# A change to a kernel

A Trainium2 kernel in Tile for eight cores. Each change is traced through the code before it is run; then its result is given, and at the end why.

## The inputs

From the reference program:

~~~python
kernel_name = 'mk_macaron_d1_jaxref_r4_f77b80'
~~~

The reference program's inputs, by name, type and shape, before any split over the cores:

~~~text
L0_attn_x: bfloat16 [2, 4096, 256]
L0_attn_Wq: bfloat16 [256, 256]
L0_attn_bq: bfloat16 [256]
L0_attn_Wk: bfloat16 [256, 256]
L0_attn_bk: bfloat16 [256]
L0_attn_Wv: bfloat16 [256, 256]
L0_attn_bv: bfloat16 [256]
L0_attn_Wo: bfloat16 [256, 256]
L0_attn_bo: bfloat16 [256]
L0_ffn_mix_kernel: bfloat16 [3, 256]
L0_ffn_W1: bfloat16 [9, 256, 64]
L0_ffn_b1: bfloat16 [9, 64]
L0_ffn_W2: bfloat16 [9, 64, 256]
L0_ffn_b2: bfloat16 [9, 256]
L0_ffn_Wo1: bfloat16 [256, 64]
L0_ffn_bo1: bfloat16 [64]
L0_ffn_Wo2: bfloat16 [64, 9]
L0_ffn_bo2: bfloat16 [9]
L0_ffn_gamma: bfloat16 [256]
L0_ffn_beta: bfloat16 [256]
~~~

## The kernel

This version passes the check below. Lines that stand in the diff are not repeated here, as marked.

~~~python
import concourse.bass as bass
from concourse import mybir
from concourse.libnrt import PhysicalAddress, get_dma_mask_from_physical, logical_to_physical_core_id
BF = mybir.dt.bfloat16
F32 = mybir.dt.float32
F16 = mybir.dt.float16
I32 = mybir.dt.int32
ACT = mybir.ActivationFunctionType
# ... lines 9 to 15 stand in the diff
    lg = arm.logical
    return logical_to_physical_core_id(lg - lg % 8 + dst_rank, 0, trn_type="TRN2")
def _masks(arm, ranks, n=4):
    taken = 0
    res = []
    for rk in ranks:
        pd = _peer(arm, rk)
        free = get_dma_mask_from_physical(arm.pa.phys, pd) & ~taken
        m = [e for e in range(16) if free >> e & 1][:n]
        assert len(m) == n, (rk, m)
        mask = sum(1 << e for e in m)
        taken |= mask
        res.append((mask, PhysicalAddress.from_phys(pd)))
    return res
# ... lines 30 to 52 stand in the diff
    D = nc.sync
    def ct(shape, dt, name):
        return cst.tile(shape, dt, name=name)
    warm = ct([1, 1], F32, "warm")
    V.memset(warm[:], 0.0)
    S.activation(warm[:], warm[:], ACT.Tanh)
    pid = nc.partition_id()
    b = (pid >> 2).with_bounds(min_val=0, max_val=1)
    r = (pid & 3).with_bounds(min_val=0, max_val=3)
    xsb = ct([128, 8, 256], BF, "xsb")
    xv = x[:, :, :].rearrange("b (j r p) d -> p b j r d", r=4, p=128)
    hx = ct([16, 256], BF, "hx")
    xc = x[:, :, :].rearrange("b (c q) d -> (b c) q d", q=512)
    def load_x(lo, hi):
        D.dma_start(out=xsb[:, lo:hi, :], in_=xv[:, bass.ds(b, 1), lo:hi, bass.ds(r, 1), :])
    kmb = ct([128, 3, 2], BF, "kmb")
    w1 = ct([128, 2, 640], BF, "w1")
    wo2b = ct([65, 9], BF, "wo2b")
    bo1b = ct([64, 1], BF, "bo1b")
    w2 = ct([128, 5, 256], BF, "w2")
    b1b = ct([128, 5], BF, "b1b")
    b2b = ct([9, 256], BF, "b2b")
    gb = ct([128, 2, 256], BF, "gb")
    bob = ct([128, 256], BF, "bob")
    wq = ct([128, 2, 256], BF, "wq")
    wkx = ct([128, 2, 257], BF, "wkx")
    bqb = ct([128, 2], BF, "bqb")
    wv = ct([128, 2, 256], BF, "wv")
    wo = ct([128, 2, 256], BF, "wo")
    bvb = ct([128, 2], BF, "bvb")
    A = nc.scalar
    W1 = ins["L0_ffn_W1"]
    W2 = ins["L0_ffn_W2"]
    B1i = ins["L0_ffn_b1"]
    bc = lambda t: t.rearrange("(o d) -> o d", o=1).broadcast_to([128, 256])
    A.dma_start(out=kmb[:], in_=ins["L0_ffn_mix_kernel"].rearrange("t (h f) -> f t h", h=2))
    load_x(0, 2)
    A.dma_start(out=w1[:, :, 512:576], in_=ins["L0_ffn_Wo1"].rearrange("(h f) m -> f h m", h=2))
    A.dma_start(out=w1[:, :, 576:640], in_=W1[8].rearrange("(h f) m -> f h m", h=2))
    for h in range(2):
        A.dma_start(out=w1[:, h, 0:512].rearrange("f (p m) -> f p m", p=8), in_=W1[0:8, h * 128:(h + 1) * 128, :].rearrange("p f m -> f p m"))
    ql = ((r * 128 + 511) & 511).with_bounds(min_val=0, max_val=511)
    qr = ((r * 128 + 128) & 511).with_bounds(min_val=0, max_val=511)
    c0 = b * 8
    cl = (c0 + ((r + 3) >> 2)).with_bounds(min_val=0, max_val=9)
    cr = (c0 + ((r + 1) >> 2)).with_bounds(min_val=0, max_val=9)
    D.dma_start(out=hx[1:8, :], in_=xc[bass.ds(cl, 7), bass.ds(ql, 1), :])
    D.dma_start(out=hx[8:15, :], in_=xc[bass.ds(cr, 7), bass.ds(qr, 1), :])
    D.dma_start(out=hx[0:1, :], in_=xc[bass.ds(c0, 1), bass.ds(ql, 1), :])
    D.dma_start(out=hx[15:16, :], in_=xc[bass.ds(c0 + 7, 1), bass.ds(qr, 1), :])
    D.dma_start(out=bo1b[:], in_=ins["L0_ffn_bo1"].rearrange("(m o) -> m o", o=1))
    D.dma_start(out=wo2b[0:64, :], in_=ins["L0_ffn_Wo2"][:, :])
    D.dma_start(out=wo2b[64:65, :], in_=ins["L0_ffn_bo2"].rearrange("(o p) -> o p", o=1))
    load_x(2, 4)
    D.dma_start(out=w2[:, 0:4, :], in_=W2[0:8].rearrange("(c t) m d -> (t m) c d", t=2))
    D.dma_start(out=w2[64:128, 4, :], in_=W2[8])
    load_x(4, 8)
    D.dma_start(out=b1b[0:64, 0:4], in_=B1i[0:8].rearrange("(c t) m -> t m c", t=2)[0])
    D.dma_start(out=b1b[64:128, 0:4], in_=B1i[0:8].rearrange("(c t) m -> t m c", t=2)[1])
    D.dma_start(out=b1b[64:128, 4:5], in_=B1i[8:9].rearrange("p m -> m p"))
    D.dma_start(out=b2b[:], in_=ins["L0_ffn_b2"][:, :])
    D.dma_start(out=gb[:, 0, :], in_=bc(ins["L0_ffn_gamma"]))
    D.dma_start(out=gb[:, 1, :], in_=bc(ins["L0_ffn_beta"]))
    D.dma_start(out=wv[:], in_=ins["L0_attn_Wv"].rearrange("(h k) e -> k h e", h=2))
    D.dma_start(out=wo[:], in_=ins["L0_attn_Wo"].rearrange("(h k) e -> k h e", h=2))
    D.dma_start(out=wq[:], in_=ins["L0_attn_Wq"].rearrange("(h k) e -> k h e", h=2))
    D.dma_start(out=wkx[:, :, 0:256], in_=ins["L0_attn_Wk"].rearrange("(h k) e -> k h e", h=2))
    D.dma_start(out=wkx[:, :, 256:257], in_=ins["L0_attn_bk"].rearrange("(h k o) -> k h o", h=2, o=1))
    D.dma_start(out=bqb[:], in_=ins["L0_attn_bq"].rearrange("(h k) -> k h", h=2))
    D.dma_start(out=bvb[:], in_=ins["L0_attn_bv"].rearrange("(h k) -> k h", h=2))
    D.dma_start(out=bob[:], in_=bc(ins["L0_attn_bo"]))
    onb = ct([128, 128], BF, "onb")
    V.memset(onb[:], 1.0)
    idb = ct([128, 128], BF, "idb")
    idh = ct([128, 128], F16, "idh")
    G.affine_select(out=idb[:], in_=onb[:], pattern=[[-1, 128]], compare_op=OP.is_equal, fill=0.0, base=0, channel_multiplier=1)
    V.tensor_copy(idh[:], idb[:])
    mhalf = ct([128, 8], F32, "mhalf")
    V.memset(mhalf[:], -0.5)
    vt = ct([16, 4], F32, "vt")
    V.memset(vt[:], 1.0)
    G.affine_select(out=vt[:], in_=vt[:], pattern=[[100, 4]], compare_op=OP.not_equal, fill=0.0, base=0, channel_multiplier=1)
    G.affine_select(out=vt[:], in_=vt[:], pattern=[[100, 4]], compare_op=OP.not_equal, fill=0.0, base=-315, channel_multiplier=1)
    valid = ct([16, 1], F32, "valid")
    V.tensor_copy(valid[:], vt[:, bass.ds(r, 1)])
    ramp = ct([128, 9], F32, "ramp")
    for p in range(9):
        V.memset(ramp[:, p:p + 1], 9.0 - p)
    kmf = ct([128, 6], F32, "kmf")
    V.tensor_copy(kmf[:], kmb[:].rearrange("f t h -> f (t h)"))
# ... lines 143 to 154 stand in the diff
    bh = ct([128, 256], F32, "bh")
    xT = ct([128, 2, 8, 130], F16, "xT")
    xT2 = ct([128, 2, 8, 130], F16, "xT2")
    hL = ct([128, 9, 2], F16, "hL")
# ... lines 159 to 165 stand in the diff
    rall = ct([128, 8, 8], F32, "rall")
# ... lines 167 to 183 stand in the diff
        V.memset(stair[:], 1.0)
        G.affine_select(out=stair[:], in_=stair[:], pattern=[[1, 896]], compare_op=OP.is_ge, fill=0.0, base=-384, channel_multiplier=-1)
        for kt in range(4):
            G.tensor_copy(msk[:, kt, :], stair[:, bass.ds((r + (3 - kt)) * 128, 128)])
    def pt(shape, dt=F32, name="w"):
        return psw.tile(shape, dt, name=name, tag="w")
    def ln_stats(srcs, parts, name, plus=0.0):
        n = len(srcs)
        mv = wk.tile([128, n, 2], F32, name=name + "mv", tag="mv", bufs=16)
        for i, s in enumerate(srcs):
            st = wk.tile([128, 6], F32, name=name + "st", tag="st", bufs=16)
            V.bn_stats(st[:parts], s)
            V.bn_aggr(mv[:parts, i, :], st[:parts])
        rs = wk.tile([128, n], F32, name=name + "rs", tag="rs", bufs=16)
        V.tensor_scalar(rs[:parts], mv[:parts, :, 1], EPS, None, op0=OP.add)
        G.tensor_tensor(rs[:parts], rs[:parts], mhalf[:parts, :n], op=OP.pow)
        if plus is None:
            return rs, mv
        nb = wk.tile([128, n], F32, name=name + "nb", tag="nb", bufs=16)
        V.scalar_tensor_tensor(nb[:parts], mv[:parts, :, 0], -1.0, rs[:parts], op0=OP.mult, op1=OP.mult)
        if plus:
            V.tensor_scalar(nb[:parts], nb[:parts], plus, None, op0=OP.add)
        return rs, nb
    def halo1():
        rs, nb = ln_stats([hx[:]], 16, "h")
        xlh = wk.tile([16, 256], F16, name="xlh", tag="xlh")
        V.tensor_scalar(nb[:16], nb[:16], valid[:], None, op0=OP.mult)
        V.tensor_scalar(rs[:16], rs[:16], valid[:], None, op0=OP.mult)
        G.tensor_scalar(xlh[:], hx[:], rs[:16, 0:1], nb[:16, 0:1], op0=OP.mult, op1=OP.add)
        ph = pt([128, 2, 16], F16, "ph")
        for h in range(2):
            T.transpose(ph[:, h, :], xlh[:, h * 128:(h + 1) * 128], idh[:16, :16])
# ... lines 216 to 301 stand in the diff
    cst_row = ct([128, 256], F32, "crow")
    def fold0():
        bsm = ct([9, 256], F32, "bsm")
        B1 = ct([128, 45], BF, "B1")
        V.memset(B1[:], 0.0)
        V.tensor_copy(B1[0:64, 0:44:11], b1b[0:64, 0:4])
        V.tensor_copy(B1[64:128, 1:45:11], b1b[64:128, 0:4])
        V.tensor_copy(B1[64:128, 44:45], b1b[64:128, 4:5])
        pb = pt([9, 256], F32, "pb")
        for c in range(5):
# ... lines 312 to 318 stand in the diff
        pw = pt([128, 2, 2, 128], BF, "pw")
        for v in range(2):
            for d in range(2):
                T.transpose(pw[:, v, d, :], wo[:, d, v * 128:(v + 1) * 128], idb[:])
        woT = ct([128, 2, 256], BF, "woT")
        S.copy(woT[:], pw[:].rearrange("p v d c -> p v (d c)"))
        pv = pt([128, 2, 256], F32, "pv")
        for e in range(2):
# ... lines 327 to 333 stand in the diff
        for v in range(2):
            T.matmul(pr[:], lhsT=bvb[:, v:v + 1].broadcast_to([128, 128]), rhs=woT[:, v, :], start=v == 0, stop=False)
# ... lines 336 to 342 stand in the diff
            for k in range(2):
                T.matmul(pa[:], lhsT=wq[:, k, e * 128:(e + 1) * 128], rhs=wkx[:, k, :], start=k == 0, stop=k == 1)
            V.tensor_reduce(sA[:, e:e + 1], pa[:, 0:256], axis=AX.X, op=OP.add)
# ... lines 346 to 352 stand in the diff
        V.memset(onf[:], 1.0)
        V.tensor_reduce(rk[:], wkx[:, :, 0:256], axis=AX.X, op=OP.add)
        V.tensor_tensor(rk[:], wkx[:, :, 256], rk[:], op=OP.subtract)
        V.tensor_tensor(gk[:], rk[:], bqb[:], op=OP.mult)
        pq = pt([128, 8], F32, "pq")
        for k in range(2):
            T.matmul(pq[:, 0:1], lhsT=onf[:], rhs=gk[:, k:k + 1], start=k == 0, stop=k == 1)
        for d in range(2):
            for k in range(2):
                T.matmul(pq[:, 1 + d:2 + d], lhsT=wkx[:, k, d * 128:(d + 1) * 128], rhs=bqb[:, k:k + 1], start=k == 0, stop=k == 1)
            for k in range(2):
                T.matmul(pq[:, 3 + d:4 + d], lhsT=Aw[:, k, d * 128:(d + 1) * 128], rhs=onb[:, 0:1], start=k == 0, stop=k == 1)
        g0 = ct([128, 1], F32, "g0")
        V.tensor_scalar(g0[:], pq[:, 0:1], 1.0 / 256, None, op0=OP.mult)
# ... lines 367 to 523 stand in the diff
        V.tensor_scalar(ok[:], rall[:].rearrange("p r j -> p (r j)"), 1e-30, None, op0=OP.is_gt)
        V.tensor_reduce(okm[:], ok[:], axis=AX.X, op=OP.min)
        pf = pt([1, 1], F32, "pf")
        T.matmul(pf[:], lhsT=okm[:], rhs=onb[:, 0:1], start=True, stop=True)
        fl = ct([1, 1], I32, "fl")
        V.tensor_copy(fl[:], pf[:])
# ... lines 530 to 545 stand in the diff
                nb = (b * 4 + ((r + off) & 3)).with_bounds(min_val=0, max_val=7)
# ... lines 547 to 558 stand in the diff
    p = pt([128, 4, 128], BF, "pmq")
    for kt in range(4):
        T.transpose(p[:, kt, :], msk[:, kt, :], idb[:])
    V.tensor_copy(mq[:], p[:])
    def scores(j, u):
# ... lines 564 to 570 stand in the diff
            V.tensor_tensor(a[:], a[:], mq[:].rearrange("p k q -> p (k q)"), op=OP.mult)
        return a
    for j in range(8):
        nm = wk.tile([128, 9], F32, name="nm", tag="nm")
        for u in range(j + 1):
            a = scores(j, u)
            V.tensor_reduce(nm[:, u:u + 1], a[:], axis=AX.X, op=OP.max)
        V.tensor_reduce(nm[:, 8:9], nm[:, 0:j + 1], axis=AX.X, op=OP.max)
        V.tensor_scalar(nm[:, 8:9], nm[:, 8:9], -1.0, None, op0=OP.mult)
        O = pso.tile([128, 257], F32, name="O", tag="O")
        for u in range(j + 1):
            a = scores(j, u)
            P = ppool.tile([128, 512], BF, name="P", tag="P")
            S.activation(P[:], a[:], ACT.Exp, bias=nm[:, 8:9])
            if u == j:
                V.tensor_tensor(P[:], P[:], mq[:].rearrange("p k q -> p (k q)"), op=OP.mult)
            pp = pt([128, 4, 128], BF, "pp")
            for n in range(4):
                T.transpose(pp[:, n, :], P[:, n * 128:(n + 1) * 128], idb[:])
            PT = ppool.tile([128, 4, 128], BF, name="PT", tag="PT", bufs=2)
            V.tensor_copy(PT[:], pp[:])
            for n in range(4):
                T.matmul(O[:], lhsT=PT[:, n, :], rhs=vslice(4 * u + n), start=u == 0 and n == 0, stop=u == j and n == 3)
        rl = wk.tile([128, 1], F32, name="rl", tag="rl")
        V.reciprocal(rl[:], O[:, 256:257])
        V.scalar_tensor_tensor(x2[:, j, :], O[:, 0:256], rl[:], x1[:, j, :], op0=OP.mult, op1=OP.add)
~~~

## The check

Each version is built for the chip and then run in the instruction-level simulator with its race detector on. The run must end, and the outputs must be finite and agree with the reference within bounds. A version can fail by a data race, a semaphore race, a deadlock, NaN or inf, wrong values, a read of memory that it has not written, or a refusal by the build. The simulator fills memory that was never written with NaN and refuses most reads of bytes that still belong to an earlier tile. Tile gives a tile its slot at its first write; tiles of one tag take their slots in the order in which the code first writes them, while other ready work may be reordered; a deadlock over slots is found when the kernel is built.

## Change 1, to the kernel above

~~~diff
--- before.py
+++ after.py
@@ -9,7 +9,7 @@
 OP = mybir.AluOpType
 AX = mybir.AxisListType
 EPS = 1e-5
-LCOL = 512 + 2 * 257
+LCOL = 256 + 257
 def input_shard_spec():
     return {}
 def _peer(arm, dst_rank):
@@ -30,23 +30,26 @@
 def kernel(tc, ins, outs):
     nc = tc.nc
     with tc.sbuf_pool(name="cst", bufs=1) as cst, \
-            tc.sbuf_pool(name="wk", bufs=3) as wk, \
+            tc.sbuf_pool(name="wk", bufs=4) as wk, \
             tc.sbuf_pool(name="pp", bufs=4) as ppool, \
             tc.psum_pool(name="ps", bufs=4) as psw, \
-            tc.psum_pool(name="po", bufs=2) as pso:
+            tc.psum_pool(name="po", bufs=1) as pso:
         _body(tc, nc, ins, outs[0], cst, wk, ppool, psw, pso)
 def _merge(items):
     import heapq
     q = []
-    for n, (start, pace, gen) in enumerate(items):
-        heapq.heappush(q, (start, n, pace, gen))
+    for n, (start, gen) in enumerate(items):
+        heapq.heappush(q, (start, n, gen))
     while q:
-        t, n, pace, gen = heapq.heappop(q)
+        t, n, gen = heapq.heappop(q)
         try:
-            next(gen)
+            d = next(gen)
         except StopIteration:
             continue
-        heapq.heappush(q, (t + pace, n, pace, gen))
+        heapq.heappush(q, (t + (1.0 if d is None else d), n, gen))
+def _drain(gen):
+    for _ in gen:
+        pass
 def _body(tc, nc, ins, out, cst, wk, ppool, psw, pso):
     x = ins["L0_attn_x"]
     V, S, G, T = nc.vector, nc.scalar, nc.gpsimd, nc.tensor
@@ -143,12 +146,12 @@
     dg = ct([128, 6, 128], BF, "dg")
     for i in range(6):
         V.tensor_scalar(dg[:, i, :], idb[:], kmf[:, i:i + 1], None, op0=OP.mult)
-    t32 = [ct([128, 256], F32, f"t32{i}") for i in range(2)]
-    hkb = [ct([128, 2, 640], BF, f"hkb{i}") for i in range(2)]
-    for i in range(2):
+    t32 = [ct([128, 128], F32, f"t32{i}") for i in range(4)]
+    hkb = [ct([128, 640], BF, f"hkb{i}") for i in range(4)]
+    for i in range(4):
         V.memset(t32[i][64:128, :], 0.0)
         V.memset(t32[i][64:65, :], 1.0)
-        V.memset(hkb[i][:, :, 512:576], 0.0)
+        V.memset(hkb[i][:, 512:576], 0.0)
     wo2 = ct([128, 9], F32, "wo2")
     bo1 = ct([64, 1], F32, "bo1")
     gh = ct([128, 256], BF, "gh")
@@ -159,7 +162,7 @@
     hR = ct([128, 9, 2], F16, "hR")
     V.memset(hL[:], 0.0)
     V.memset(hR[:], 0.0)
-    edge = [ct([128, 2, 2, 2], F16, f"edge{g}") for g in range(4)]
+    edge = [ct([128, 2, 2], F16, f"edge{g}") for g in range(8)]
     x1 = ct([128, 8, 256], F32, "x1")
     x2 = ct([128, 8, 256], F32, "x2")
     rla = ct([128, 8], F32, "rla")
@@ -167,17 +170,20 @@
     stair = ct([128, 896], BF, "stair")
     msk = ct([128, 4, 128], BF, "msk")
     eall = ct([128, 8, 32], F16, "eall")
-    mine = [ct([128, LCOL], BF, f"mine{i}") for i in range(4)]
-    every = [ct([128, 4, LCOL], BF, f"every{i}") for i in range(4)]
-    qT = [ct([128, 2, 256], BF, f"qT{i}") for i in range(4)]
-    osb = [ct([128, 2, 256], BF, f"osb{i}") for i in range(4)]
-    orx = [ct([128, 8, 512], BF, f"orx{i}") for i in range(4)]
-    orx2 = [nc.dram_tensor(f"orx2_{i}", [128, 8, 512], BF) for i in range(4)]
+    mine = [ct([128, LCOL], BF, f"mine{i}") for i in range(8)]
+    every = [ct([128, 4, LCOL], BF, f"every{i}") for i in range(8)]
+    qT = [ct([128, 2, 128], BF, f"qT{i}") for i in range(8)]
+    osb = [ct([128, 256], BF, f"osb{i}") for i in range(8)]
+    orx = [ct([128, 8, 256], BF, f"orx{i}") for i in range(8)]
+    orx2 = [nc.dram_tensor(f"orx2_{i}", [128, 8, 256], BF) for i in range(8)]
+    crowR = ct([128, 256], BF, "crowR")
     def consts2():
         V.memset(w2[0:64, 4, :], 0.0)
-        for g in range(4):
-            V.memset(mine[g][:, 512:].rearrange("p (s c) -> p s c", s=2)[:, :, 256:257], 1.0)
+        V.memset(crowR[:], 0.0)
+        for g in range(8):
+            V.memset(mine[g][:, 512:513], 1.0)
         V.memset(wo2[:], 0.0)
+    def consts2b():
         V.tensor_copy(wo2[0:65, :], wo2b[:])
         V.tensor_copy(bo1[:], bo1b[:])
     def consts3():
@@ -216,86 +222,72 @@
         V.tensor_copy(xT[:, :, :, 0], ph[:, :, 0:8])
         V.tensor_copy(xT[:, :, :, 129], ph[:, :, 8:16])
     xlns = {}
-    def ffn_a(g, src, xTt, which):
-        rs, nb = ln_stats([src(2 * g + i) for i in range(2)], 128, f"a{which}")
-        xln = wk.tile([128, 2, 256], F16, name="xln", tag=f"xln{min(which, 2)}", bufs=4)
-        for i in range(2):
-            G.tensor_scalar(xln[:, i, :], src(2 * g + i), rs[:, i:i + 1], nb[:, i:i + 1], op0=OP.mult, op1=OP.add)
-        xlns[which, g] = xln
-        yield
-        p = pt([128, 2, 2, 128], F16, "ptr")
+    def ffn_a(j, src, which):
+        rs, nb = ln_stats([src], 128, f"a{which}")
+        yield 0.9
+        xln = wk.tile([128, 256], F16, name="xln", tag=f"xln{min(which, 2)}", bufs=8)
+        G.tensor_scalar(xln[:], src, rs[:, 0:1], nb[:, 0:1], op0=OP.mult, op1=OP.add)
+        xlns[which, j] = xln
+    def ffn_t(j, xTt, which):
+        xln = xlns[which, j]
+        p = pt([128, 2, 128], F16, "ptr")
         for h in range(2):
-            for i in range(2):
-                T.transpose(p[:, h, i, :], xln[:, i, h * 128:(h + 1) * 128], idh[:])
-        S.copy(xTt[:, :, 2 * g:2 * g + 2, 1:129], p[:])
+            T.transpose(p[:, h, :], xln[:, h * 128:(h + 1) * 128], idh[:])
+        S.copy(xTt[:, :, j, 1:129], p[:])
         if which >= 2:
-            V.tensor_copy(edge[g][:].rearrange("p e s h -> p h s e"), p[:, :, :, 0:128:127])
-    def ffn_b(g, xTt, which, fin):
-        par = g % 2
-        xln = xlns[which, g]
-        pm = pt([128, 2, 256], F32, "pm")
+            V.tensor_copy(edge[j][:].rearrange("p e h -> p h e"), p[:, :, 0:128:127])
+    def ffn_b(j, xTt, which, src, dst):
+        par = j % 4
+        xln = xlns[which, j]
+        pm = pt([128, 2, 128], F32, "pm")
         for h in range(2):
             for t in range(3):
-                T.matmul(pm[:, h, :], lhsT=dg[:, t * 2 + h, :], rhs=xTt[:, h, 2 * g:2 * g + 2, t:t + 128], start=t == 0, stop=t == 2)
-        xm = wk.tile([128, 2, 256], F16, name="xm", tag="xm")
+                T.matmul(pm[:, h, :], lhsT=dg[:, t * 2 + h, :], rhs=xTt[:, h, j, t:t + 128], start=t == 0, stop=t == 2)
+        xm = wk.tile([128, 2, 128], F16, name="xm", tag="xm")
         S.copy(xm[:], pm[:])
-        yield
+        yield 1.2
         p4 = pt([128, 512], F32, "p4")
         for h in range(2):
-            T.matmul(p4[:, 0:256], lhsT=w1[:, h, 512:640], rhs=xm[:, h, :], start=h == 0, stop=h == 1)
-        S.activation(t32[par][0:64, :], p4[0:64, 0:256], ACT.Tanh, bias=bo1[:])
-        p8 = p4[:, 288:416].rearrange("p (i c) -> p i c", i=2)
-        hs = []
-        for i in range(2):
-            hp = pt([128, 512], F32, "hp")
-            hs.append(hp)
-            for h in range(2):
-                T.matmul(hp[:], lhsT=xm[:, h, i * 128:(i + 1) * 128], rhs=w1[:, h, 0:512], start=h == 0, stop=h == 1)
-        for i in range(2):
-            for h in range(2):
-                T.matmul(p8[:, i, :], lhsT=xm[:, h, i * 128:(i + 1) * 128], rhs=w1[:, h, 576:640], start=h == 0, stop=h == 1)
-        for i in range(2):
-            T.matmul(p4[:, 256 + 16 * i:265 + 16 * i], lhsT=t32[par][:, i * 128:(i + 1) * 128], rhs=wo2[:], start=True, stop=True)
-        sc = p4[:, 256:288].rearrange("p (i c) -> p i c", i=2)[:, :, 0:9]
-        yield
-        mx = wk.tile([128, 2], F32, name="mx", tag="mx", bufs=6)
-        eq = wk.tile([128, 2, 9], F32, name="eq", tag="eq", bufs=6)
-        V.tensor_reduce(mx[:], sc, axis=AX.X, op=OP.max)
-        for i in range(2):
-            V.scalar_tensor_tensor(eq[:, i, :], sc[:, i, :], mx[:, i:i + 1], ramp[:], op0=OP.is_equal, op1=OP.mult)
-        mx2 = wk.tile([128, 2], F32, name="mx2", tag="mx2", bufs=6)
-        V.tensor_reduce(mx2[:], eq[:], axis=AX.X, op=OP.max)
+            T.matmul(p4[:, 0:128], lhsT=w1[:, h, 512:640], rhs=xm[:, h, :], start=h == 0, stop=h == 1)
+        S.activation(t32[par][0:64, :], p4[0:64, 0:128], ACT.Tanh, bias=bo1[:])
+        xb = wk.tile([128, 256], F32, name="xb", tag="xb")
+        G.tensor_tensor(xb[:], src, bh[:], op=OP.add)
+        yield 0.9
+        sc = p4[:, 128:137]
+        T.matmul(sc, lhsT=t32[par][:], rhs=wo2[:], start=True, stop=True)
+        p8 = p4[:, 144:208]
+        for h in range(2):
+            T.matmul(p8, lhsT=xm[:, h, :], rhs=w1[:, h, 576:640], start=h == 0, stop=h == 1)
+        hp = psw.tile([128, 512], F32, name="hp", tag="s", bufs=3)
+        for h in range(2):
+            T.matmul(hp[:], lhsT=xm[:, h, :], rhs=w1[:, h, 0:512], start=h == 0, stop=h == 1)
+        mx = wk.tile([128, 2], F32, name="mx", tag="mx")
+        eq = wk.tile([128, 9], F32, name="eq", tag="eq")
+        V.tensor_reduce(mx[:, 0:1], sc, axis=AX.X, op=OP.max)
+        V.scalar_tensor_tensor(eq[:], sc, mx[:, 0:1], ramp[:], op0=OP.is_equal, op1=OP.mult)
+        V.tensor_reduce(mx[:, 1:2], eq[:], axis=AX.X, op=OP.max)
         hk = hkb[par]
-        V.tensor_tensor(hk[:, :, 512:521], eq[:], mx2[:].unsqueeze(2).broadcast_to([128, 2, 9]), op=OP.is_equal)
-        V.tensor_tensor(hk[:, :, 576:640], p8, hk[:, :, 520:521].broadcast_to([128, 2, 64]), op=OP.mult)
-        for i in range(2):
-            V.tensor_tensor(hk[:, i, 0:512].rearrange("p (c m) -> p c m", c=8), hs[i][:].rearrange("p (c m) -> p c m", c=8),
-                            hk[:, i, 512:520].unsqueeze(2).broadcast_to([128, 8, 64]), op=OP.mult)
-        yield
-        hm = wk.tile([128, 2, 5, 128], BF, name="hm", tag="hm", bufs=2)
-        for i in range(2):
-            pk = pt([128, 5, 128], BF, "pk")
-            for c in range(5):
-                T.transpose(pk[:, c, :], hk[:, i, c * 128:(c + 1) * 128], idb[:])
-            S.copy(hm[:, i], pk[:])
-        yield
-        pc = pt([128, 2, 256], F32, "pc")
-        for i in range(2):
-            T.matmul(pc[:, i, :], lhsT=idh[:], rhs=xln[:, i, :], start=True, stop=False)
-            for c in range(5):
-                T.matmul(pc[:, i, :], lhsT=hm[:, i, c, :], rhs=w2[:, c, :], start=False, stop=c == 4)
-        rs, mv = ln_stats([pc[:, i, :] for i in range(2)], 128, f"b{which}", None)
-        t2 = wk.tile([128, 2, 256], F32, name="t2", tag="t2")
-        for i in range(2):
-            V.scalar_tensor_tensor(t2[:, i, :], pc[:, i, :], mv[:, i, 0:1], gh[:], op0=OP.subtract, op1=OP.mult)
-        yield
-        for i in range(2):
-            xb = wk.tile([128, 256], F32, name="xb", tag="xb")
-            src, dst = fin(2 * g + i)
-            G.tensor_tensor(xb[:], src, bh[:], op=OP.add)
-            V.scalar_tensor_tensor(dst, t2[:, i, :], rs[:, i:i + 1], xb[:], op0=OP.mult, op1=OP.add)
-    fin1 = lambda j: (xsb[:, j, :], x1[:, j, :])
-    fin2 = lambda j: (x2[:, j, :], osb[j // 2][:, j % 2, :])
+        V.tensor_scalar(hk[:, 512:521], eq[:], mx[:, 1:2], None, op0=OP.is_equal)
+        yield 1.0
+        V.tensor_tensor(hk[:, 0:512].rearrange("p (c m) -> p c m", c=8), hp[:].rearrange("p (c m) -> p c m", c=8),
+                        hk[:, 512:520].unsqueeze(2).broadcast_to([128, 8, 64]), op=OP.mult)
+        V.tensor_tensor(hk[:, 576:640], p8, hk[:, 520:521].broadcast_to([128, 64]), op=OP.mult)
+        yield 1.0
+        hm = wk.tile([128, 5, 128], BF, name="hm", tag="hm")
+        pk = pt([128, 5, 128], BF, "pk")
+        for c in range(5):
+            T.transpose(pk[:, c, :], hk[:, c * 128:(c + 1) * 128], idb[:])
+        S.copy(hm[:], pk[:])
+        yield 1.2
+        pc = pt([128, 256], F32, "pc")
+        T.matmul(pc[:], lhsT=idh[:], rhs=xln[:], start=True, stop=False)
+        for c in range(5):
+            T.matmul(pc[:], lhsT=hm[:, c, :], rhs=w2[:, c, :], start=False, stop=c == 4)
+        rs, mv = ln_stats([pc[:]], 128, f"b{which}", None)
+        t2 = wk.tile([128, 256], F32, name="t2", tag="t2")
+        V.scalar_tensor_tensor(t2[:], pc[:], mv[:, 0, 0:1], gh[:], op0=OP.subtract, op1=OP.mult)
+        yield 2.2
+        V.scalar_tensor_tensor(dst, t2[:], rs[:, 0:1], xb[:], op0=OP.mult, op1=OP.add)
     Aw = ct([128, 2, 256], BF, "Aw")
     wvo = ct([128, 2, 256], BF, "wvo")
     cq = ct([128, 2], F32, "cq")
@@ -312,7 +304,7 @@
             T.matmul(pb[:], lhsT=B1[:, c * 9:(c + 1) * 9], rhs=w2[:, c, :], start=c == 0, stop=c == 4)
         V.tensor_copy(bsm[:], b2b[:])
         V.tensor_tensor(w2[0:9, 4, :], pb[:], bsm[:], op=OP.add)
-        yield
+        yield 1.0
         V.tensor_scalar(gh[:], gb[:, 0, :], 0.5, None, op0=OP.mult)
         V.tensor_scalar(bh[:], gb[:, 1, :], 0.5, None, op0=OP.mult)
     def fold():
@@ -327,7 +319,7 @@
             for v in range(2):
                 T.matmul(pv[:, e, :], lhsT=wv[:, v, e * 128:(e + 1) * 128], rhs=woT[:, v, :], start=v == 0, stop=v == 1)
         S.copy(wvo[:], pv[:])
-        yield
+        yield 1.0
         nob = ct([128, 128], BF, "nob")
         V.memset(nob[:], -1.0)
         pr = pt([128, 256], F32, "pr")
@@ -336,7 +328,11 @@
         for e in range(2):
             T.matmul(pr[:], lhsT=nob[:], rhs=wvo[:, e, :], start=False, stop=e == 1)
         V.tensor_tensor(cst_row[:], pr[:], bob[:], op=OP.add)
-        yield
+        hi = ct([128, 256], BF, "hi")
+        V.tensor_copy(hi[:], cst_row[:])
+        V.tensor_copy(crowR[0:1, :], hi[0:1, :])
+        V.tensor_tensor(crowR[32:33, :], cst_row[32:33, :], hi[32:33, :], op=OP.subtract)
+        yield 1.0
         sA = ct([128, 2], F32, "sA")
         for e in range(2):
             pa = pt([128, 257], F32, "pa")
@@ -346,7 +342,7 @@
             V.tensor_tensor(sA[:, e:e + 1], pa[:, 256:257], sA[:, e:e + 1], op=OP.subtract)
             V.tensor_scalar(sA[:, e:e + 1], sA[:, e:e + 1], 1.0 / 256, None, op0=OP.mult)
             V.tensor_scalar(Aw[:, e, :], pa[:, 0:256], sA[:, e:e + 1], 1.0 / 16, op0=OP.add, op1=OP.mult)
-        yield
+        yield 1.0
         rk = ct([128, 2], F32, "rk")
         gk = ct([128, 2], F32, "gk")
         onf = ct([128, 128], F32, "onf")
@@ -367,157 +363,147 @@
         V.tensor_scalar(cq[:], pq[:, 1:3], g0[:], 1.0 / 16, op0=OP.add, op1=OP.mult)
         V.tensor_tensor(cq[:], cq[:], pq[:, 3:5], op=OP.subtract)
     def kslice(kt, h):
-        sl, rr = kt // 4, kt % 4
-        o = h * 256 + (sl % 2) * 128
-        return every[sl // 2][:, rr, o:o + 128]
+        return every[kt // 4][:, kt % 4, h * 128:(h + 1) * 128]
     def vslice(kt):
-        sl, rr = kt // 4, kt % 4
-        o = 512 + (sl % 2) * 257
-        return every[sl // 2][:, rr, o:o + 257]
+        return every[kt // 4][:, kt % 4, 256:513]
     ov = out[:, :, :].rearrange("b (j r p) d -> b p r j d", r=4, p=128)
     with tc.collective(replica_groups=[list(range(8))],
-                       shared_outs=[hL[:], hR[:], rall[:], eall[:]] + [e[:] for e in every] + [o[:] for o in orx + orx2], sems=18) as cc:
-        kvsem, edsem, osem = cc.sems[0:4], cc.sems[4:8], cc.sems[8:12]
-        fsem, e2sem, o2sem = cc.sems[12], cc.sems[13], cc.sems[14:18]
-        def proj(g):
-            rs, nb = ln_stats([x1[:, 2 * g + i, :] for i in range(2)], 128, "p", 1.0)
-            y = wk.tile([128, 2, 256], BF, name="y", tag="y")
-            for i in range(2):
-                G.tensor_scalar(y[:, i, :], x1[:, 2 * g + i, :], rs[:, i:i + 1], nb[:, i:i + 1], op0=OP.mult, op1=OP.add)
-            yield
-            p = pt([128, 2, 2, 128], BF, "pty")
+                       shared_outs=[hL[:], hR[:], rall[:], eall[:]] + [e[:] for e in every] + [o[:] for o in orx + orx2], sems=27) as cc:
+        kvsem, edsem, osem = cc.sems[0:8], cc.sems[8:16], cc.sems[16:24]
+        fsem, e2sem, o2sem = cc.sems[24], cc.sems[25], cc.sems[26]
+        def proj(j):
+            rs, nb = ln_stats([x1[:, j, :]], 128, "p", 1.0)
+            y = wk.tile([128, 256], BF, name="y", tag="y")
+            S.activation(y[:], x1[:, j, :], ACT.Identity, bias=nb[:, 0:1], scale=rs[:, 0:1])
+            yield 2.0
+            p = pt([128, 2, 128], BF, "pty")
             for h in range(2):
-                for i in range(2):
-                    T.transpose(p[:, h, i, :], y[:, i, h * 128:(h + 1) * 128], idb[:])
-            m = mine[g]
-            yT = m[:, 0:512].rearrange("p (h t) -> p h t", h=2)
-            S.copy(m[:, 0:512], p[:].rearrange("p h i t -> p (h i t)"))
-            yield
-            pv = pt([128, 2, 256], F32, "pvv")
-            for i in range(2):
+                T.transpose(p[:, h, :], y[:, h * 128:(h + 1) * 128], idb[:])
+            m = mine[j]
+            yT = m[:, 0:256].rearrange("p (h t) -> p h t", h=2)
+            S.copy(m[:, 0:256], p[:].rearrange("p h t -> p (h t)"))
+            yield 0.7
+            pv = pt([128, 256], F32, "pvv")
+            T.matmul(pv[:], lhsT=onb[:], rhs=crowR[:], start=True, stop=False)
+            for e in range(2):
+                T.matmul(pv[:], lhsT=yT[:, e, :], rhs=wvo[:, e, :], start=False, stop=e == 1)
+            S.copy(m[:, 256:512], pv[:])
+            yield 0.3
+            pq = pt([128, 2, 128], F32, "pqq")
+            for d in range(2):
                 for e in range(2):
-                    T.matmul(pv[:, i, :], lhsT=yT[:, e, i * 128:(i + 1) * 128], rhs=wvo[:, e, :], start=e == 0, stop=e == 1)
-            S.copy(m[:, 512:].rearrange("p (s c) -> p s c", s=2)[:, :, 0:256], pv[:])
+                    T.matmul(pq[:, d, :], lhsT=Aw[:, e, d * 128:(d + 1) * 128], rhs=yT[:, e, :], start=e == 0, stop=e == 1)
+                S.activation(qT[j][:, d, :], pq[:, d, :], ACT.Identity, bias=cq[:, d:d + 1])
+            yield 0.6
             for arm in tc.SwitchCoreId([mybir.EngineType.Pool], n=128):
                 rank = arm.logical % 8
                 base = rank - rank % 4
                 tr = []
                 for mask, pa in _masks(arm, [base + i for i in range(4)]):
-                    tr.append(bass.RemoteDMATransfer(dma_engine_mask=mask, srcs=[m[:]], dsts=[bass.Dst(every[g][:, rank % 4, :], rid=pa.rid, pnc=pa.pnc, write_sem=kvsem[g].sem)], alu_op=bass.HOSTGEN_ALU_COPY))
+                    tr.append(bass.RemoteDMATransfer(dma_engine_mask=mask, srcs=[m[:]], dsts=[bass.Dst(every[j][:, rank % 4, :], rid=pa.rid, pnc=pa.pnc, write_sem=kvsem[j].sem)], alu_op=bass.HOSTGEN_ALU_COPY))
                 cc.remote_dma_fused(tr)
-            yield
-            pq = pt([128, 2, 256], F32, "pqq")
-            for d in range(2):
-                for e in range(2):
-                    T.matmul(pq[:, d, :], lhsT=Aw[:, e, d * 128:(d + 1) * 128], rhs=yT[:, e, :], start=e == 0, stop=e == 1)
-                S.activation(qT[g][:, d, :], pq[:, d, :], ACT.Identity, bias=cq[:, d:d + 1])
-            for i in range(2):
-                G.tensor_tensor(x1[:, 2 * g + i, :], x1[:, 2 * g + i, :], cst_row[:], op=OP.add)
-        def attn(g):
-            cc.wait_inc(kvsem[g], 16, acquire=[every[g][:]], expected_ns=5000)
-            O = [pso.tile([128, 257], F32, name="O", tag="O") for _ in range(2)]
-            nk = [8 * g + 4, 8 * g + 8]
-            units = [(list(range(2 * i, 2 * i + 2)), True) for i in range(4 * g + 2)] + [(list(range(8 * g + 4, 8 * g + 8)), False)]
-            def soft(n_u, kts, both):
-                w = 256 if both else 128
-                s = psw.tile([128, 512], F32, name="s", tag="s", bufs=2)
-                for n, kt in enumerate(kts):
+        n_soft = [0]
+        def attn(j, pace):
+            cc.wait_inc(kvsem[j], 16, acquire=[every[j][:]], expected_ns=4000)
+            O = pso.tile([128, 257], F32, name="O", tag="O")
+            def soft(u):
+                s = psw.tile([128, 512], F32, name="s", tag="s", bufs=3)
+                for n in range(4):
                     for h in range(2):
-                        T.matmul(s[:, n * w:(n + 1) * w], lhsT=kslice(kt, h), rhs=qT[g][:, h, 256 - w:256], start=h == 0, stop=h == 1)
+                        T.matmul(s[:, n * 128:(n + 1) * 128], lhsT=kslice(4 * u + n, h), rhs=qT[j][:, h, :], start=h == 0, stop=h == 1)
                 a = ppool.tile([128, 512], F32, name="a", tag="a")
-                if n_u % 4 == 3:
+                n_soft[0] += 1
+                if n_soft[0] % 4 == 3:
                     S.activation(a[:], s[:], ACT.Abs)
                 else:
                     V.tensor_scalar(a[:].bitcast(I32), s[:].bitcast(I32), 0x7FFFFFFF, None, op0=OP.bitwise_and)
                 P = ppool.tile([128, 512], BF, name="P", tag="P")
                 S.activation(P[:], a[:], ACT.Exp)
-                if not both:
-                    G.tensor_tensor(P[:], P[:], msk[:].rearrange("p k q -> p (k q)"), op=OP.mult)
-                elif kts[0] >= 8 * g:
-                    m0 = kts[0] - 8 * g
-                    pv = P[:].rearrange("p (k w) -> p k w", k=2)[:, :, 0:128]
-                    G.tensor_tensor(pv, pv, msk[:, m0:m0 + 2, :], op=OP.mult)
+                if u == j:
+                    V.tensor_tensor(P[:], P[:], msk[:].rearrange("p k q -> p (k q)"), op=OP.mult)
                 return P
-            def av(kts, both, P):
-                w = 256 if both else 128
-                for n, kt in enumerate(kts):
-                    for i in ([0, 1] if both else [1]):
-                        o = n * w + (i * 128 if both else 0)
-                        T.matmul(O[i][:], lhsT=P[:, o:o + 128], rhs=vslice(kt), start=kt == 0, stop=kt == nk[i] - 1)
+            def av(u, P):
+                for n in range(4):
+                    T.matmul(O[:], lhsT=P[:, n * 128:(n + 1) * 128], rhs=vslice(4 * u + n), start=u == 0 and n == 0, stop=u == j and n == 3)
+            order = [j] + list(range(j)) if False else list(range(j + 1))
             pend = []
-            for n_u, (kts, both) in enumerate(units):
-                pend.append((kts, both, soft(n_u, kts, both)))
+            for u in order:
+                pend.append((u, soft(u)))
                 if len(pend) > 2:
                     av(*pend.pop(0))
-                yield
+                yield pace
             while pend:
                 av(*pend.pop(0))
-                yield
-            for i in range(2):
-                j = 2 * g + i
-                V.reciprocal(rla[:, j:j + 1], O[i][:, 256:257])
-                V.scalar_tensor_tensor(x2[:, j, :], O[i][:, 0:256], rla[:, j:j + 1], x1[:, j, :], op0=OP.mult, op1=OP.add)
-            yield
-            yield from ffn_a(g, lambda j: x2[:, j, :], xT2, 2)
+                yield pace * 0.6
+            V.reciprocal(rla[:, j:j + 1], O[:, 256:257])
+            V.scalar_tensor_tensor(x2[:, j, :], O[:, 0:256], rla[:, j:j + 1], x1[:, j, :], op0=OP.mult, op1=OP.add)
+            yield 0.4
+            yield from ffn_a(j, x2[:, j, :], 2)
+            yield 0.8
+            ffn_t(j, xT2, 2)
+            yield 0.8
             for arm in tc.SwitchCoreId([mybir.EngineType.Pool], n=128):
                 rank = arm.logical % 8
                 base, rr = rank - rank % 4, rank % 4
                 (mr, par_), (ml, pal) = _masks(arm, [base + (rr + 1) % 4, base + (rr + 3) % 4])
-                lo = 2 * g + (1 if rr == 3 else 0)
-                ro = 2 * g + (0 if rr == 0 else 1)
+                lo = j + (1 if rr == 3 else 0)
+                ro = j + (0 if rr == 0 else 1)
                 cc.remote_dma_fused([
-                    bass.RemoteDMATransfer(dma_engine_mask=mr, srcs=[edge[g][:, 1]], dsts=[bass.Dst(hL[:, lo:lo + 2, :], rid=par_.rid, pnc=par_.pnc, write_sem=edsem[g].sem)], alu_op=bass.HOSTGEN_ALU_COPY),
-                    bass.RemoteDMATransfer(dma_engine_mask=ml, srcs=[edge[g][:, 0]], dsts=[bass.Dst(hR[:, ro:ro + 2, :], rid=pal.rid, pnc=pal.pnc, write_sem=edsem[g].sem)], alu_op=bass.HOSTGEN_ALU_COPY)])
-        def ffn1(g):
-            yield from ffn_a(g, lambda j: xsb[:, j, :], xT, 1)
-            yield
-            yield from ffn_b(g, xT, 1, fin1)
-            yield
-            yield from proj(g)
-        def store(g, rx):
+                    bass.RemoteDMATransfer(dma_engine_mask=mr, srcs=[edge[j][:, 1]], dsts=[bass.Dst(hL[:, lo, :], rid=par_.rid, pnc=par_.pnc, write_sem=edsem[j].sem)], alu_op=bass.HOSTGEN_ALU_COPY),
+                    bass.RemoteDMATransfer(dma_engine_mask=ml, srcs=[edge[j][:, 0]], dsts=[bass.Dst(hR[:, ro, :], rid=pal.rid, pnc=pal.pnc, write_sem=edsem[j].sem)], alu_op=bass.HOSTGEN_ALU_COPY)])
+        def ffn1a(j):
+            yield from ffn_a(j, xsb[:, j, :], 1)
+        def ffn1(j):
+            ffn_t(j, xT, 1)
+            yield 0.9
+            yield from ffn_b(j, xT, 1, xsb[:, j, :], x1[:, j, :])
+            yield 0.5
+            yield from proj(j)
+        def store(j, rx):
             for bb in range(2):
-                for s in range(2):
-                    D.dma_start(out=ov[bb, :, :, 2 * g + s, :], in_=rx[:, 4 * bb:4 * bb + 4, s * 256:(s + 1) * 256])
+                D.dma_start(out=ov[bb, :, :, j, :], in_=rx[:, 4 * bb:4 * bb + 4, :])
         waited = set()
-        def ffn2(g):
-            for k in (g, g + 1):
-                if k < 4 and k not in waited:
+        def ffn2(j):
+            for k in (j, j + 1):
+                if k < 8 and k not in waited:
                     waited.add(k)
-                    cc.wait_inc(edsem[k], 8, acquire=[hL[:, 2 * k:2 * k + 3], hR[:, 2 * k:2 * k + 3]], expected_ns=3500)
-            V.tensor_copy(xT2[:, :, 2 * g:2 * g + 2, 0], hL[:, 2 * g:2 * g + 2, :].rearrange("p s h -> p h s"))
-            V.tensor_copy(xT2[:, :, 2 * g:2 * g + 2, 129], hR[:, 2 * g + 1:2 * g + 3, :].rearrange("p s h -> p h s"))
-            yield
-            yield from ffn_b(g, xT2, 2, fin2)
-            yield
-            cc.remote_dma_broadcast_einops(orx[g][:], osb[g][:].rearrange("p s d -> p (s d)"), remote_sem=osem[g], repeat="R p f -> S p R f")
-            yield
-            yield
-            cc.wait_inc(osem[g], 16, acquire=[orx[g][:]])
-            store(g, orx[g])
+                    cc.wait_inc(edsem[k], 8, acquire=[hL[:, k:k + 2], hR[:, k:k + 2]], expected_ns=3000)
+            V.tensor_copy(xT2[:, :, j, 0], hL[:, j, :])
+            V.tensor_copy(xT2[:, :, j, 129], hR[:, j + 1, :])
+            yield 0.4
+            yield from ffn_b(j, xT2, 2, x2[:, j, :], osb[j][:])
+            yield 0.6
+            cc.remote_dma_broadcast_einops(orx[j][:], osb[j][:], remote_sem=osem[j], repeat="R p f -> S p R f")
+            yield 3.5
+            cc.wait_inc(osem[j], 16, acquire=[orx[j][:]])
+            store(j, orx[j])
         def early():
+            consts2()
+            yield 1.5
             halo1()
-            yield
-            consts2()
-            yield
+            yield 2.0
+            consts2b()
+            yield 2.0
             yield from fold0()
-            yield
+            yield 1.0
             yield from fold()
-            yield
+            yield 1.0
             consts3()
         def flags():
             cc.remote_dma_broadcast_einops(rall[:], rla[:], remote_sem=fsem, repeat="R p f -> S p R f")
             yield
-        _merge([(0, 1.0, early())] + [(0.1 + 4.6 * g, 1.2, ffn1(g)) for g in range(4)] + [
-            (23.0, 1.1, attn(0)),
-            (29.0, 1.1, attn(1)),
-            (41.0, 1.1, attn(2)),
-            (56.0, 1.1, attn(3)),
-            (62.0, 1.5, ffn2(0)),
-            (74.0, 1.5, ffn2(1)),
-            (90.0, 0.1, flags()),
-            (92.0, 1.2, ffn2(2)),
-            (95.0, 1.2, ffn2(3)),
-        ])
+        T1 = [9.0 + 3.5 * j for j in range(8)]
+        plan = [(5.0, early())]
+        plan += [(5.5 + (0 if j == 0 else 2.5) + 0.6 * j, ffn1a(j)) for j in range(8)]
+        plan += [(T1[j], ffn1(j)) for j in range(8)]
+        A = [26.5, 30.0, 33.5, 37.0, 43.0, 50.5, 59.5, 70.0]
+        P = [1.1, 1.1, 1.1, 1.5, 1.5, 1.5, 1.5, 1.5]
+        plan += [(A[j], attn(j, P[j])) for j in range(8)]
+        F = [43.0, 47.0, 52.0, 57.0, 64.0, 80.0, 88.0, 91.0]
+        plan += [(F[j], ffn2(j)) for j in range(8)]
+        plan += [(88.5, flags())]
+        with tc.manual_schedule(engines={mybir.EngineType.Pool}):
+            _merge(plan)
         cc.wait_inc(fsem, 16, acquire=[rall[:]])
         ok = ct([128, 64], F32, "ok")
         okm = ct([128, 1], BF, "okm")
@@ -530,16 +516,15 @@
         fv = nc.values_load(fl[0:1, 0:1], min_val=0, max_val=128)
         with tc.If(fv < THRESH):
             slow(tc, nc, V, S, G, T, ct, pt, wk, ppool, pso, kslice, vslice, qT, msk, idb, x1, x2)
-            for g in range(4):
-                for _ in ffn_a(g, lambda j: x2[:, j, :], xT2, 3):
-                    pass
+            for j in range(8):
+                _drain(ffn_a(j, x2[:, j, :], 3))
+                ffn_t(j, xT2, 3)
             ed2 = ct([128, 2, 8, 2], F16, "ed2")
             V.tensor_copy(ed2[:, 0].rearrange("p s h -> p h s"), xT2[:, :, :, 1])
             V.tensor_copy(ed2[:, 1].rearrange("p s h -> p h s"), xT2[:, :, :, 128])
             cc.remote_dma_broadcast_einops(eall[:], ed2[:].rearrange("p e s h -> p (e s h)"), remote_sem=e2sem, repeat="R p f -> S p R f")
             cc.wait_inc(e2sem, 16, acquire=[eall[:]])
             ev = eall[:].rearrange("p r (e s h) -> p r e s h", e=2, s=8)
-            pads = []
             for e, off in ((1, 3), (0, 1)):
                 pd = ct([128, 10, 2], F16, f"pad{e}")
                 V.memset(pd[:], 0.0)
@@ -547,12 +532,12 @@
                 V.tensor_copy(pd[:, 1:9, :], ev[:, bass.ds(nb, 1), e, :, :].rearrange("p r s h -> p (r s) h"))
                 st = ((r + 3) >> 2).with_bounds(min_val=0, max_val=1) if e else (1 + ((r + 1) >> 2)).with_bounds(min_val=1, max_val=2)
                 V.tensor_copy(xT2[:, :, :, 0 if e else 129], pd[:, bass.ds(st, 8), :].rearrange("p s h -> p h s"))
-            for g in range(4):
-                for _ in ffn_b(g, xT2, 3, fin2):
-                    pass
-                cc.remote_dma_broadcast_einops(orx2[g][:], osb[g][:].rearrange("p s d -> p (s d)"), remote_sem=o2sem[g], repeat="R p f -> S p R f")
-                cc.wait_inc(o2sem[g], 16, acquire=[orx2[g][:]])
-                store(g, orx2[g])
+            for j in range(8):
+                _drain(ffn_b(j, xT2, 3, x2[:, j, :], osb[j][:]))
+                cc.remote_dma_broadcast_einops(orx2[j][:], osb[j][:], remote_sem=o2sem, repeat="R p f -> S p R f")
+            cc.wait_inc(o2sem, 128, acquire=[o[:] for o in orx2])
+            for j in range(8):
+                store(j, orx2[j])
 THRESH = 128
 def slow(tc, nc, V, S, G, T, ct, pt, wk, ppool, pso, kslice, vslice, qT, msk, idb, x1, x2):
     mq = ct([128, 4, 128], BF, "mq")
@@ -564,7 +549,7 @@
         s = pt([128, 512], F32, "s")
         for n in range(4):
             for h in range(2):
-                T.matmul(s[:, n * 128:(n + 1) * 128], lhsT=qT[j // 2][:, h, (j % 2) * 128:(j % 2 + 1) * 128], rhs=kslice(4 * u + n, h), start=h == 0, stop=h == 1)
+                T.matmul(s[:, n * 128:(n + 1) * 128], lhsT=qT[j][:, h, :], rhs=kslice(4 * u + n, h), start=h == 0, stop=h == 1)
         a = ppool.tile([128, 512], F32, name="a", tag="a")
         V.tensor_scalar(a[:].bitcast(I32), s[:].bitcast(I32), 0x7FFFFFFF, None, op0=OP.bitwise_and)
         if u == j:
~~~

### Trace

1. Hunks in order.
   - LCOL becomes 513.
   - Pools: `wk` gets bufs=4 and `pso` bufs=1. `_merge` now takes each delay from the yielded value, and `_drain` is new.
   - `t32`/`hkb` become four single-tile sets. `edge`, `mine`, `every`, `qT`, `osb`, `orx` and `orx2` become eight of half size. `crowR` is new, and `consts2` is split into `consts2`/`consts2b`.
   - `ffn_a`/`ffn_t`/`ffn_b` work per tile j. `hp` takes PSUM tag "s", and `xb` moves from the end of the ffn to its second segment.
   - `fold0`/`fold` yield 1.0, and `fold` writes `hi` and `crowR`.
   - `kslice`/`vslice` are re-indexed. There are 27 semaphores. `proj` and `attn` work per j, and the constant row goes into the V matmul.
   - The edge sends, `ffn2`, `store` and the schedule are rewritten, with Pool under `manual_schedule`.
   - The slow path runs per j, with one `o2sem` waited to 128.

2. PSUM slots. Tag "w" has 4, "s" has 3 and "O" has 1: 8 banks. The widest tiles, `p4`, `hp` and `s` among them, are at 512 fp32 = 2 KiB. `pk` is 5*128*2 = 1280 B and `pa` 257*4 = 1028 B. The Trainium skill on PSUM gives 8 banks of 2 KiB, so the count fits exactly.

3. Layout. `mine[j]` holds y-transposed in 0:256, V in 256:512 and ones at 512. `vslice` takes 256:513, which is 257 columns and matches `O` [128, 257]. `kslice(kt, h)` takes h*128 to (h+1)*128, ending at 256. For kt = 0, 13 and 31 the pairs are every[0] row 0, every[3] row 1 and every[7] row 3; all in range.

4. Is the constant row still added once? `crowR` is zeroed, row 0 gets `hi`, and row 32 gets `cst_row - hi`. An all-ones `onb` sums the 128 rows, so every V row gains `cst_row`. Dividing by `O[:, 256:257]` returns it once, and the old `x1 += cst_row` is gone. The subtraction's two inputs both start at partition 32, one quadrant. The values agree.

5. Semaphores. Slices 0:8, 8:16 and 16:24, then indices 24, 25 and 26, make 27. Eight `orx2` broadcasts at the 16 each formerly waited for give 128, matching `cc.wait_inc(o2sem, 128, ...)`. Two edge arrivals still meet 8, and four KV sends still meet 16.

6. Edge slots. Rank 3 of a group sends its right edge to hL[j+1], and rank 0 sends its left edge to hR[j]. `ffn2(j)` reads hL[j] and hR[j+1] after waiting for edges j and j+1. For j=0 on rank 0, hL[0] is the memset zero; for j=7 on rank 3, hR[8] is zero. The indices close.

7. The merged order decides which write precedes which read, since dependencies are recorded as the code issues instructions. `early()` starts at 5.0.
   - 5.0: `consts2()`, then `yield 1.5`.
   - 6.5: `halo1()`, then `yield 2.0`.
   - 8.5: `consts2b()`, then `yield 2.0`.
   - 10.5: the first part of `fold0`, ending with `V.tensor_tensor(w2[0:9, 4, :], ...)`, then `yield 1.0`.
   - 11.5: `V.tensor_scalar(gh[:], ...)` and `V.tensor_scalar(bh[:], gb[:, 1, :], 0.5, ...)`.
   - 12.5 onward: `fold` gives `wvo`; 13.5 `crowR`; 14.5 `Aw`; 15.5 `cq`; 16.5 `consts3`.

8. Now tile 0. `ffn1a(0)` runs statistics at 5.5 and writes `xln` at 6.4. `ffn1(0)` starts at T1[0] = 9.0.
   - 9.0: `ffn_t(0, xT, 1)` finds `xlns[1, 0]`; `yield 0.9`.
   - 9.9: the first `ffn_b` segment, `pm` and `xm`. The halo columns were written at 6.5. `yield 1.2`.
   - 11.1: `p4`, the tanh with `bo1` (written at 8.5), and `G.tensor_tensor(xb[:], src, bh[:], op=OP.add)`.

9. Is `bh` written before 11.1? Its only printed writer is the second part of `fold0`, at 11.5. Its creation, `bh = ct([128, 256], F32, "bh")`, has no memset after it, and the lines omitted around it appear in the diff without another writer. The heap pops 11.1 before 11.5, so the read is issued first. There is no write for it to depend on, and a tile gets its slot only at its first write. The later write can only be ordered after the read, so reordering cannot repair it.

10. The old code read `bh` in the last `ffn_b` segment, several yields later and after `fold0`. The move of `xb` to the second segment removed that margin. A middle trip, `ffn1(1)`, starts at 12.5 and reads `bh` at 14.6, and the last, `ffn1(7)`, starts at 33.5; both follow the write. Only tile 0 fails, but it does so on every core.

11. Other constants for tile 0. `wo2` is used at 12.0 after 8.5. `w2` and `gh` are used at 15.2 after 11.5. `proj(0)` follows: 15.2+2.2 = 17.4, +0.5 = 17.9, then transposes at 19.9 and V at 20.6, after `crowR` at 13.5. `msk` is written at 16.5, before attention at 26.5. These are closed by the schedule times.

12. Edge wait order. `attn(5)` starts at 50.5, and its six units end at 59.5. Two drains reach 61.3; then +0.4, +0.9, +0.8 and +0.8 put its edge send at 64.2. `ffn2(4)` starts at 64.0 and waits for `edsem[5]`. If that wait sits on Pool in manual order, every core waits ahead of its own send. The engine of `cc.wait_inc` is not printed, so a hang is only possible, and it lies far later than tile 0.

13. Ranking. The read of `bh` is certain from the fixed heap order and comes early. The possible hang in step 12 depends on an unseen engine and comes later. NaN in `x1` would be the consequence of the same unwritten read if it were let through. The forecast is failure by a read of a tile not yet written.

Verdict before the run: it reads memory that it has not written, or goes out of bounds (chance of passing: 4 in 100).

### Result

The version read memory that it had not written, or went out of bounds.

~~~text
concourse.bass_interp.WorkerFailure: Worker process crashed during simulation: 1 (exit code 1), 2 (exit code 1), 3 (exit code 1), 4 (exit code 1), 5 (exit code 1), 6 (exit code 1), 7 (exit code 1), 8 (exit code 1)
Worker 1 raised RuntimeError: Attempt to read data for sbuf tensor bh_223 (id: 44) accessed memory that's uninitialized
(The other workers' errors are in this exception's `raised`, and on stderr.)
~~~

## Trying a fix

Step 9 already found this fault. The message's tensor bh_223 is the tile `bh`: tile 0 issues its `xb` read at 11.1, and `fold0` issues the only printed write at 11.5. A repair can issue that write before 11.1; `gb` is its only source.

~~~diff
--- before.py
+++ after.py
@@ -305,7 +305,7 @@
         V.tensor_copy(bsm[:], b2b[:])
         V.tensor_tensor(w2[0:9, 4, :], pb[:], bsm[:], op=OP.add)
-        yield 1.0
         V.tensor_scalar(gh[:], gb[:, 0, :], 0.5, None, op0=OP.mult)
         V.tensor_scalar(bh[:], gb[:, 1, :], 0.5, None, op0=OP.mult)
+        yield 1.0
     def fold():
         pw = pt([128, 2, 2, 128], BF, "pw")
~~~

Both scalings are now issued at 10.5, ahead of the read at 11.1, so Tile makes the Pool add wait for the write. The yield stays behind them, so `fold` still starts at 12.5 and no other time moves. No slot or byte is added. The remaining risk is a second fault hidden behind this one, in the new send order or slot reuse; the edge and `kvsem` times recounted from the plan show none. Chance of passing: 80 in 100.

The patched version passed the check.

The run confirms that issuing the write of `bh` at 10.5, ahead of the read at 11.1, lets the check pass; the patched version was not run on a chip. The patch cures the fault and gives up no part of the change, only the later place of the two scalings. The `gh` line moved with it, and no run tested that alone: its first read, at 15.2, already followed 11.5. By the same order of issue, writing `bh` in `consts2b` at 8.5 should serve as well.

## Why change 1 failed

The deciding rule comes from the code's heap order: `_merge` fixes the order in which instructions are emitted, and a read has only earlier-emitted writes to depend on.

In the kernel before the change the read stood in the last `ffn_b` segment, at 8.5, against a write at 3.0.

A chip would be harmed, by the code: tile 0 of `x1` would add whatever bytes lay in `bh`.

The trace in hindsight. Steps 7 to 9 decided it, and their times hold on a recount. The later times also hold: 14.6 for `ffn1(1)`, 15.2 for `w2` and `gh`, 64.2 for the send of `attn(5)`.

Step 12 rested on an unprinted engine: "If that wait sits on Pool". By default `cc.wait_inc` executes nothing and holds no engine; later accesses to the acquired `hL` and `hR` slices wait, and the first of these are Vector copies. The condition is therefore not met. The patched version keeps the same 64.0 and 64.2 order and passes, which agrees.

To carry over. When a read is moved to an earlier segment of a generator merged by start times and yields, add up the times for the first tile and check that the constant's only writer is emitted before it.
